# A change to a kernel

A Trainium2 kernel in Tile for eight cores. Each change is traced through the code before it is run; then its result is given, and at the end why.

## The inputs

From the reference program:

~~~python
kernel_name = 'mk_adaln_d1_jaxref_r8_c9245c'
~~~

The reference program's inputs, by name, type and shape, before any split over the cores:

~~~text
L0_attn_x: bfloat16 [4, 256, 256]
L0_attn_Wq: bfloat16 [256, 256]
L0_attn_bq: bfloat16 [256]
L0_attn_Wk: bfloat16 [256, 256]
L0_attn_bk: bfloat16 [256]
L0_attn_Wv: bfloat16 [256, 256]
L0_attn_bv: bfloat16 [256]
L0_attn_Wo: bfloat16 [256, 256]
L0_attn_bo: bfloat16 [256]
L0_ffn_router_weight: bfloat16 [64, 256]
L0_ffn_gate_up_proj: bfloat16 [64, 256, 192]
L0_ffn_down_proj: bfloat16 [64, 96, 256]
L0_c: bfloat16 [4, 256]
L0_wmod: bfloat16 [256, 1536]
~~~

## The kernel

This version passes the check below.

~~~python
import numpy as np
import ml_dtypes
import concourse.bass as bass
import concourse.tile as tile
from concourse import mybir
from concourse.libnrt import PhysicalAddress, get_dma_mask_from_physical, logical_to_physical_core_id
BF = mybir.dt.bfloat16
F32 = mybir.dt.float32
ACT = mybir.ActivationFunctionType
ALU = mybir.AluOpType
AX = mybir.AxisListType
ET = mybir.EngineType
GROUP = [list(range(8))]
def input_shard_spec():
    return {
        "L0_attn_x": (("core_a", "core_b"), None, None),
        "L0_c": (("core_a", "core_b"), None),
    }
def _tables():
    bf = ml_dtypes.bfloat16
    i = np.arange(128)
    ident = np.eye(128)
    tri = np.where(i[None, :] <= i[:, None], 0.0, -1e30)
    ltri = (i[:, None] < i[None, :]).astype(np.float64)
    blk = np.zeros((128, 128))
    blk[i, i // 16] = 1.0
    blk[i, 24 + i // 16] = 1.0
    cst = np.concatenate([tri, tri.T, ltri, -ident, blk, i[:, None] <= i[None, :]], axis=1)
    inv = 1.0 / 10000.0 ** (np.arange(8, dtype=np.float32) / np.float32(8))
    fr = np.arange(256, dtype=np.float32)[:, None] * inv[None, :]
    d = np.arange(128) % 16
    sgn = np.where(np.arange(128) % 2 == 0, -1.0, 1.0)[:, None]
    cos = np.cos(fr)[:, d // 2].T * 0.5
    sin = np.sin(fr)[:, d // 2].T * 0.5 * sgn
    par = (np.arange(128) // 16) % 2
    trig = np.zeros((2, 128, 1024))
    for hf in range(2):
        ca, sa = cos[:, hf * 128:hf * 128 + 128], sin[:, hf * 128:hf * 128 + 128]
        ms = [(par == e)[:, None] for e in range(2)]
        trig[hf] = np.concatenate([ca, cos[:, 0:128], sa, sin[:, 0:128]] + [t_ * m for m in ms for t_ in (ca, sa)], axis=1)
    core = np.zeros((8, 128, 16), np.float32)
    for p in range(8):
        core[p, :, 0] = 0.0 if p % 2 else -1e30
        core[p, :, 1:9] = (np.arange(8) < p)[None, :]
        core[p, :, 9] = p % 2
    return ident.astype(bf), cst.astype(bf), trig.astype(bf), core
def kernel(tc: tile.TileContext, ins: dict, outs: list) -> None:
    nc = tc.nc
    x, c = ins["L0_attn_x"], ins["L0_c"]
    wmod = ins["L0_wmod"]
    out = outs[0]
    id_np, cst_np, trig_np, core_np = _tables()
    id_d = nc.inline_tensor(id_np, name="k_id")
    cst_d = nc.inline_tensor(cst_np, name="k_cst")
    trig_d = nc.inline_tensor(trig_np, name="k_trig")
    core_d = nc.inline_tensor(core_np, name="k_core")
    V, A, P, G, SP = nc.vector, nc.scalar, nc.tensor, nc.gpsimd, nc.sync
    with tc.sbuf_pool(name="sb", bufs=1) as sb, tc.psum_pool(name="ps", bufs=6) as pp, tc.psum_pool(name="p1", bufs=1) as p1, \
            tc.sbuf_pool(name="wk", bufs=3) as wk, \
            tc.manual_schedule(engines={ET.PE, ET.Activation, ET.DVE, ET.Pool, ET.SP}):
        def bank(shape, dt=F32, name="pb"):
            return pp.tile(shape, dt, name=name, tag="bank")
        def S(shape, dt, name):
            return sb.tile(shape, dt, name=name)
        xb = S([128, 2, 256], BF, "xb")
        ident_t = S([128, 128], BF, "ident")
        ident = ident_t[:]
        crow = S([1, 256], BF, "crow")
        wnat = {nm: S([128, 2, 256], BF, "n" + nm) for nm in ("Wq", "Wk", "Wv", "Wo")}
        wm = S([128, 2, 1536], BF, "wm")
        cst = S([128, 6, 128], BF, "cst")
        trig = S([128, 1024], BF, "trig")
        trigk = trig[:, 0:512].rearrange("p (r t) -> p r t", r=2)
        trigq = trig[:, 512:1024].rearrange("p (s r t) -> p s r t", s=2, r=2)
        core = S([128, 16], F32, "core")
        rnat = S([64, 256], BF, "rnat")
        brow = S([2, 256], BF, "brow")
        bro2 = S([2, 256], BF, "bro2")
        brw2 = S([2, 256], BF, "brw2")
        def wsrc(nm):
            return ins["L0_attn_" + nm][:, :].rearrange("(k p) f -> p k f", p=128)
        zt = S([128, 512], BF, "zt")
        V.memset(zt[:], 0.0)
        ones = S([128, 128], BF, "ones")
        V.memset(ones[:], 1.0)
        mhalf = S([128, 1], F32, "mhalf")
        G.memset(mhalf[:], -0.5)
        warm = S([1, 1], F32, "warm")
        A.dma_start(out=crow[:], in_=c[:, :])
        A.dma_start(out=ident, in_=id_d[:, :])
        A.activation(warm[:], zt[0:1, 0:1], ACT.Tanh)
        A.dma_start(out=brow[0:1, :], in_=ins["L0_attn_bk"][:].unsqueeze(0))
        A.dma_start(out=brow[1:2, :], in_=ins["L0_attn_bq"][:].unsqueeze(0))
        SP.dma_start(out=xb[:, 0, :], in_=x[0, 0:128, :])
        SP.dma_start(out=xb[:, 1, :], in_=x[0, 128:256, :])
        SP.dma_start(out=wnat["Wq"][:], in_=wsrc("Wq"))
        SP.dma_start(out=wm[:, :, 0:512], in_=wmod[:, 0:512].rearrange("(k p) f -> p k f", p=128))
        G.dma_start(out=wnat["Wk"][:], in_=wsrc("Wk"))
        G.dma_start(out=bro2[0:1, :], in_=ins["L0_attn_bv"][:].unsqueeze(0))
        vpid = V.partition_id()
        xown = xb[:, bass.ds(vpid % 2, 1), :].squeeze(1)
        pid = SP.partition_id()
        SP.dma_start(out=trig[:], in_=trig_d[bass.ds(pid % 2, 1), :, :].squeeze(0))
        SP.dma_start(out=cst[:], in_=cst_d[:, :].rearrange("p (a b) -> p a b", a=6))
        SP.dma_start(out=wnat["Wv"][:], in_=wsrc("Wv"))
        SP.dma_start(out=core[:], in_=core_d[bass.ds(pid, 1), :, :].squeeze(0))
        SP.dma_start(out=wm[:, :, 512:1536], in_=wmod[:, 512:1536].rearrange("(k p) f -> p k f", p=128))
        SP.dma_start(out=wnat["Wo"][:], in_=wsrc("Wo"))
        SP.dma_start(out=rnat[:], in_=ins["L0_ffn_router_weight"][:, :])
        fy = p1.tile([128, 512], F32, name="fy", tag="y")
        def filler(n, fb=fy):
            for _ in range(n):
                P.matmul(fb[:], zt[:, 0:128], zt[:], start=True, stop=True)
        gu_d = ins["L0_ffn_gate_up_proj"]
        dn_d = ins["L0_ffn_down_proj"]
        NL = 8
        eg = 64 // NL
        gu = [S([128, eg, 2, 2, 96], BF, f"gu{g}") for g in range(NL)]
        dn = S([128, 48, 256], BF, "dn")
        dv = dn_d.rearrange("(g e) (i j) h -> g i e (j h)", e=4, j=3)
        def load_gu(eng, g, parts):
            n = eg // parts
            for i in range(parts):
                es = slice(i * n, i * n + n)
                eng.dma_start(out=gu[g][:, es].rearrange("p e k w i -> p e (k w i)"), in_=gu_d[g * eg + i * n:g * eg + i * n + n, :, :].rearrange("e (p k) f -> p e (k f)", k=2))
        for g in range(NL):
            load_gu(SP, g, 1 if g < 2 else 2)
        def load_dn(eng, a, b):
            for e in range(4):
                eng.dma_start(out=dn[e:128:4, a:b, :].rearrange("p (g j) h -> p g (j h)", j=3), in_=dv[a // 3:b // 3, :, e].rearrange("g i f -> i g f"))
        tri, triT, ltri, nident, blk, keep = (cst[:, i, :] for i in range(6))
        xh = S([128, 2, 256], BF, "xh")
        st = S([128, 3, 6], F32, "st")
        mv = S([128, 3, 2], F32, "mv")
        rs = S([128, 3], F32, "rs")
        ve = S([128, 3], F32, "ve")
        def stats(i, src):
            V.bn_stats(st[:, i, :], src)
            V.bn_aggr(mv[:, i, :], st[:, i, :])
            V.tensor_scalar(ve[:, i:i + 1], mv[:, i, 1:2], 1e-5, None, ALU.add)
            G.tensor_tensor(rs[:, i:i + 1], ve[:, i:i + 1], mhalf[:], ALU.pow)
        filler(5)
        stats(1, xb[:, 0, :])
        cps = bank([128, 2], F32, "cps")
        for k in range(2):
            P.matmul(cps[:, k:k + 1], crow[0:1, k * 128:(k + 1) * 128], ones[0:1, 0:1], start=True, stop=True)
        filler(2)
        cth = S([128, 2], F32, "cth")
        A.activation(cth[:], cps[:], ACT.Tanh, scale=0.5)
        cs2 = S([128, 2], F32, "cs2")
        csf = S([128, 2], F32, "csf")
        csb = S([128, 2, 2], BF, "csb")
        stats(0, xown)
        V.scalar_tensor_tensor(cs2[:], cth[:], 1.0, cps[:], ALU.add, ALU.mult)
        V.tensor_scalar(csb[:, :, 0], cs2[:], 0.5, None, ALU.mult)
        G.tensor_scalar(csf[:], cs2[:], 0.5, None, ALU.mult)
        G.tensor_tensor(csb[:, :, 1], csf[:], csb[:, :, 0], ALU.subtract)
        V.tensor_scalar(xh[:, 1, :], xb[:, 0, :], mv[:, 1, 0:1], rs[:, 1:2], ALU.subtract, ALU.mult)
        V.tensor_scalar(xh[:, 0, :], xown, mv[:, 0, 0:1], rs[:, 0:1], ALU.subtract, ALU.mult)
        b2 = brow[:].rearrange("r (a two) -> r a two", two=2)
        s2 = brw2[:].rearrange("r (a two) -> r a two", two=2)
        G.tensor_copy(s2[:, :, 0], b2[:, :, 1])
        G.tensor_copy(s2[:, :, 1], b2[:, :, 0])
        G.dma_start(out=bro2[1:2, :], in_=ins["L0_attn_bo"][:].unsqueeze(0))
        wT = {nm: S([128, 2, 256], BF, "T" + nm) for nm in ("Wk", "Wq")}
        wR = {nm: S([128, 2, 256], BF, "R" + nm) for nm in ("Wk", "Wq")}
        def wtr(nm):
            ps = bank([128, 2, 256], BF, "t" + nm)
            for o in range(2):
                for k in range(2):
                    P.transpose(ps[:, k, o * 128:(o + 1) * 128], wnat[nm][:, o, k * 128:(k + 1) * 128], ident)
            A.copy(wT[nm][:], ps[:])
            pv = ps[:].rearrange("p k (a two) -> p (k a) two", two=2)
            rv = wR[nm][:].rearrange("p k (a two) -> p (k a) two", two=2)
            A.copy(rv[:, :, 0], pv[:, :, 1])
            A.copy(rv[:, :, 1], pv[:, :, 0])
        mps = p1.tile([128, 12], F32, name="mps", tag="o")
        modc = S([128, 12], F32, "modc")
        def mod_mm(j, base, step, parts=1, dst=mps):
            n = 2 * parts
            for i in range(n):
                k, q = divmod(i, parts)
                P.matmul(dst[:, j:j + 1], wm[:, k, base:base + 127 * step + 1:step], csb[:, k, q:q + 1], start=(i == 0), stop=(i == n - 1))
        wtr("Wk")
        wtr("Wq")
        hps = bank([128, 2, 2, 128], BF, "hps")
        hT = S([128, 2, 2, 128], BF, "hT")
        for b in (1, 0):
            for k in range(2):
                P.transpose(hps[:, k, b, :], xh[:, b, k * 128:(k + 1) * 128], ident)
        for j in range(4):
            mod_mm(j, j * 128, 1)
        V.tensor_copy(modc[:, 0:2], mps[:, 0:2])
        V.tensor_scalar(modc[:, 2:4], mps[:, 2:4], 1.0, None, ALU.add)
        for k in range(2):
            V.tensor_scalar(hT[:, k], hps[:, k], modc[:, 2 + k:3 + k], modc[:, k:k + 1], ALU.mult, ALU.add)
        bps = bank([128, 2, 4], BF, "bps")
        for k in range(2):
            P.transpose(bps[:, k, 0:2], brow[:, k * 128:(k + 1) * 128], ident[0:2, 0:2])
            P.transpose(bps[:, k, 2:4], brw2[:, k * 128:(k + 1) * 128], ident[0:2, 0:2])
        bcol = S([128, 2, 4], F32, "bcol")
        V.tensor_copy(bcol[:], bps[:])
        qx = S([128, 2, 2, 128], BF, "qx")
        kT = S([128, 2, 2, 128], BF, "kT")
        def qk_mm(t):
            os = slice(t * 128, t * 128 + 128)
            kps = bank([128, 2, 256], F32, f"kps{t}")
            qps = bank([128, 2, 128], F32, f"qps{t}")
            for k in range(2):
                for r, w_ in enumerate((wT, wR)):
                    P.matmul(kps[:, r, :], w_["Wk"][:, k, os], hT[:, k].rearrange("p b t -> p (b t)"), start=(k == 0 and r == 0), stop=(k == 1), skip_group_check=True)
            for r, w_ in enumerate((wT, wR)):
                for k in range(2):
                    P.matmul(qps[:, r, :], w_["Wq"][:, k, os], hT[:, k, 0, :], start=(k == 0), stop=(k == 1))
            return kps, qps
        def qk_rope(t, kps, qps):
            qb = wk.tile([128, 2, 128], BF, name=f"qb{t}", tag="qb")
            kt = wk.tile([128, 2, 256], BF, name=f"kt{t}", tag="kt")
            if t == 0:
                for r in range(2):
                    V.scalar_tensor_tensor(kt[:, r, :], kps[:, r, :], bcol[:, t, 2 * r:2 * r + 1], trigk[:, r, :], ALU.add, ALU.mult)
            else:
                kb = wk.tile([128, 2, 256], BF, name=f"kb{t}", tag="kb")
                for r in range(2):
                    A.activation(kb[:, r, :], kps[:, r, :], ACT.Identity, bias=bcol[:, t, 2 * r:2 * r + 1])
                V.tensor_tensor(kt[:], kb[:], trigk, ALU.mult)
            for r in range(2):
                A.activation(qb[:, r, :], qps[:, r, :], ACT.Identity, bias=bcol[:, t, 2 * r + 1:2 * r + 2])
            V.tensor_tensor(kT[:, t].rearrange("p b t -> p (b t)"), kt[:, 0, :], kt[:, 1, :], ALU.add)
            qt = wk.tile([128, 2, 2, 128], BF, name=f"qt{t}", tag="qt")
            V.tensor_tensor(qt[:], qb[:].unsqueeze(1).broadcast_to([128, 2, 2, 128]), trigq, ALU.mult)
            V.tensor_tensor(qx[:, t], qt[:, :, 0, :], qt[:, :, 1, :], ALU.add)
        kq0 = qk_mm(0)
        kq1 = qk_mm(1)
        qk_rope(0, *kq0)
        qk_rope(1, *kq1)
        psv = bank([128, 2, 256], BF, "wtv")
        for o in range(2):
            for k in range(2):
                P.transpose(psv[:, k, o * 128:(o + 1) * 128], wnat["Wv"][:, o, k * 128:(k + 1) * 128], ident)
        wvT = S([128, 2, 256], BF, "wvT")
        A.copy(wvT[:], psv[:])
        filler(5)
        dgs = S([128, 4, 128], BF, "dgs")
        vx = S([128, 2, 16, 17], BF, "vx")
        G.memset(vx[:, 0, :, 16:17], 1.0)
        G.tensor_copy(vx[:, 1, :, 16], core[:, 9:10].broadcast_to([128, 16]))
        def v_mm(b):
            for k in range(2):
                P.matmul(vps[:, b, :], hT[:, k, b, :], wvT[:, k, :], start=(k == 0), stop=(k == 1))
        m4 = S([128, 2, 2, 2, 2, 2], F32, "m4")
        def pass1(t, pr):
            sps = [bank([128, 2, 2, 128], F32, f"sp{t}{pr}{r}") for r in range(2)]
            for s in range(2):
                for r in range(2):
                    rg = 2 * pr + r
                    rows = slice(32 * rg, 32 * rg + 32)
                    P.matmul(sps[r][:, s].rearrange("p b t -> p (b t)"), qx[rows, t, s, :], kT[rows, t].rearrange("p b t -> p (b t)"), start=(s == 0), stop=False, tile_position=(32 * rg, 0), skip_group_check=True)
            for r in range(2):
                P.matmul(sps[r][:, :, 0, :], ident, tri.unsqueeze(1).broadcast_to([128, 2, 128]), start=False, stop=True, skip_group_check=True)
            for r in range(2):
                V.tensor_reduce(m4[:, t, pr, r], sps[r][:], AX.X, ALU.max)
        mpad = [S([128, 128], BF, f"mpad{t}") for t in range(2)]
        mT = [S([128, 128], BF, f"mT{t}") for t in range(2)]
        for t in range(2):
            G.memset(mpad[t][:], 0.0)
        def mmax(t):
            mv_ = m4[:, t].rearrange("p a r s b -> p (a r) s b")
            mp4 = mpad[t][:].rearrange("p (r j) -> p r j", r=4)
            V.scalar_tensor_tensor(mp4[:, :, 0:2], mv_[:, :, :, 1], core[:, 0:1], mv_[:, :, :, 0], ALU.add, ALU.max)
            V.tensor_scalar(mp4[:, :, 2:4], mp4[:, :, 0:2], core[:, 0:1], None, ALU.subtract)
        def mtr(t):
            mtp = bank([128, 128], BF, f"mtp{t}")
            P.transpose(mtp[:], mpad[t][:], ident)
            V.tensor_copy(mT[t][:], mtp[:])
        pT = S([128, 2, 4, 2, 2, 128], BF, "pT")
        def pass2(t, pr):
            sps = [bank([128, 2, 2, 128], F32, f"st{t}{pr}{r}") for r in range(2)]
            for b in range(2):
                for s in range(2):
                    for r in range(2):
                        rg = 2 * pr + r
                        rows = slice(32 * rg, 32 * rg + 32)
                        P.matmul(sps[r][:, b, s, :], kT[rows, t, b, :], qx[rows, t, s, :], start=(b == 0 and s == 0), stop=False, tile_position=(32 * rg, 0), skip_group_check=True)
            for b in range(2):
                for s in range(2):
                    for r in range(2):
                        rg = 2 * pr + r
                        rows = slice(32 * rg, 32 * rg + 32)
                        col = 32 * rg + 2 * b + s
                        P.matmul(sps[r][:, b, s, :], nident[rows, col:col + 1].broadcast_to([32, 128]), mT[t][rows, :], start=False, stop=False, tile_position=(32 * rg, 0), skip_group_check=True)
            for r in range(2):
                rg = 2 * pr + r
                P.matmul(sps[r][:, 0], ident, triT.unsqueeze(1).broadcast_to([128, 2, 128]), start=False, stop=True, skip_group_check=True)
                A.activation(pT[:, t, rg].rearrange("p b s q -> p (b s q)"), sps[r][:].rearrange("p b s q -> p (b s q)"), ACT.Exp)
        def direct(t, pr, masked):
            sps = [bank([128, 2, 2, 128], F32, f"sd{t}{pr}{r}") for r in range(2)]
            for b in range(2):
                for s in range(2):
                    for r in range(2):
                        rg = 2 * pr + r
                        rows = slice(32 * rg, 32 * rg + 32)
                        P.matmul(sps[r][:, b, s, :], kT[rows, t, b, :], qx[rows, t, s, :], start=(b == 0 and s == 0), stop=not masked, tile_position=(32 * rg, 0), skip_group_check=True)
            for r in range(2):
                rg = 2 * pr + r
                if masked:
                    P.matmul(sps[r][:, 0], ident, triT.unsqueeze(1).broadcast_to([128, 2, 128]), start=False, stop=True, skip_group_check=True)
                A.activation(pT[:, t, rg].rearrange("p b s q -> p (b s q)"), sps[r][:].rearrange("p b s q -> p (b s q)"), ACT.Exp)
        def mask(t, pr, eng=V):
            pv = pT[:, t, 2 * pr:2 * pr + 2, 0]
            eng.tensor_tensor(pv, pv, keep.unsqueeze(1).unsqueeze(1).broadcast_to([128, 2, 2, 128]), ALU.mult)
        sq = S([128, 2, 4, 128], BF, "sq")
        mx2 = S([16, 2], F32, "mx2")
        okt = S([16, 1], BF, "okt")
        oki = S([1, 1], mybir.dt.int32, "oki")
        ops_ = []
        rec = S([128, 16], F32, "rec")
        ob = S([128, 16, 16], BF, "ob")
        oT = S([128, 2, 128], BF, "oT")
        def av_mm(t):
            ops_.append(bank([128, 8, 17], F32, f"ops{t}"))
            for rg in range(4):
                for s in range(2):
                    h = t * 8 + rg * 2 + s
                    for b in range(2):
                        P.matmul(ops_[t][:, h - 8 * t, :], pT[:, t, rg, b, s, :], vx[:, b, h, :], start=(b == 0), stop=(b == 1))
        def av_rec(t):
            hs = slice(8 * t, 8 * t + 8)
            V.reciprocal(rec[:, hs], ops_[t][:, :, 16])
        def av_norm(t):
            hs = slice(8 * t, 8 * t + 8)
            V.tensor_tensor(ob[:, hs, :], ops_[t][:, :, 0:16], rec[:, hs].unsqueeze(2).broadcast_to([128, 8, 16]), ALU.mult)
        def av_flip(t, eng=None):
            otp = bank([128, 128], BF, f"otp{t}")
            P.transpose(otp[:], ob[:, 8 * t:8 * t + 8, :].rearrange("p h d -> p (h d)"), ident)
            if eng is None:
                V.tensor_copy(oT[:, t, :], otp[:])
            else:
                eng.copy(oT[:, t, :], otp[:])
        for t, eng in ((0, G), (1, V)):
            eng.tensor_tensor(sq[:, t, 2:4, :], kT[:, t], kT[:, t], ALU.mult)
            eng.tensor_tensor(sq[:, t, 0:2, :], qx[:, t], qx[:, t], ALU.mult)
        fin = S([128, 8, 256], BF, "fin")
        G.memset(fin[:], 0.0)
        direct(0, 0, False)
        direct(0, 1, False)
        for j in range(4):
            mod_mm(4 + j, (512 if j < 2 else 1280) + (j % 2) * 128, 1, parts=2)
        for k in range(2):
            P.matmul(mps[:, 8 + 2 * k:10 + 2 * k], bro2[:, k * 128:(k + 1) * 128], ident[0:2, 0:2], start=True, stop=True)
        bcb = S([128, 2, 2], BF, "bcb")
        filler(1)
        sg4 = S([128, 4], F32, "sg4")
        ab4 = S([128, 4], F32, "ab4")
        gcol = S([128, 4], F32, "gcol")
        xo = S([128, 256], BF, "xo")
        V.tensor_copy(xo[:], xown)
        V.tensor_scalar(sg4[:], mps[:, 4:8], 0.0, -0.5, ALU.is_ge, ALU.add)
        V.scalar_tensor_tensor(ab4[:], sg4[:], 4.0, mps[:, 4:8], ALU.mult, ALU.mult)
        V.scalar_tensor_tensor(gcol[:], ab4[:], 0.5, sg4[:], ALU.max, ALU.mult)
        V.tensor_copy(bcb[:].rearrange("p k b -> p (k b)"), mps[:, 8:12])
        nb = bank([16, 3, 128], F32, "nb")
        for t in range(2):
            for i in range(2):
                P.matmul(nb[:, 0, :], blk[:, 16 * t:16 * t + 16], sq[:, t, i, :], start=(t == 0 and i == 0), stop=(t == 1), skip_group_check=True)
            P.matmul(nb[:, 1:3, :], blk[:, 16 * t:16 * t + 16], sq[:, t, 2:4, :], start=False, stop=(t == 1), skip_group_check=True)
        V.tensor_reduce(mx2[:, 0:1], nb[:, 0, :], AX.X, ALU.max)
        V.tensor_reduce(mx2[:, 1:2], nb[:, 1:3, :], AX.XY, ALU.max)
        V.tensor_scalar(okt[:], mx2[:, 0:1], mx2[:, 1:2], 6400.0, ALU.mult, ALU.is_le)
        direct(1, 0, False)
        vps = bank([128, 2, 256], F32, "vps")
        v_mm(0)
        v_mm(1)
        direct(1, 1, True)
        okp = bank([1, 2], F32, "okp")
        P.matmul(okp[:, 0:1], ones[0:16, 0:1], okt[:], start=True, stop=True)
        filler(1)
        for o in range(2):
            G.tensor_scalar(dgs[:, o, :], ident, gcol[:, o:o + 1], None, ALU.mult)
        wops = p1.tile([128, 2, 256], F32, name="wops", tag="o")
        for k in range(2):
            for o in range(2):
                P.matmul(wops[:, k, o * 128:(o + 1) * 128], wnat["Wo"][:, o, k * 128:(k + 1) * 128], dgs[:, o, :], start=True, stop=True)
        mask(0, 0)
        mask(0, 1)
        V.tensor_copy(vx[:, 0, :, 0:16], vps[:, 0].rearrange("p (h d) -> p h d", h=16))
        V.tensor_copy(oki[:], okp[:, 0:1])
        V.tensor_scalar(vx[:, 1, :, 0:16], vps[:, 1].rearrange("p (h d) -> p h d", h=16), core[:, 9:10], None, ALU.mult)
        mask(1, 0, G)
        for o in range(2, 4):
            G.tensor_scalar(dgs[:, o, :], ident, gcol[:, o:o + 1], None, ALU.mult)
        identf = S([128, 128], F32, "identf")
        G.tensor_copy(identf[:], ident)
        corb = S([1, 8], BF, "corb")
        G.tensor_copy(corb[:], core[0:1, 1:9])
        TG = (2, 3, 4, 7, 8, 9, 10, 11, 13, 15)
        gT = S([128, 10, 2, 2, 3, 128], BF, "gT")
        def regroup(g, eng, ms=slice(0, 4)):
            gt, el = divmod(4 * g, eg)
            src = gu[gt][:, el:el + 4].rearrange("p e k w (a j) -> p (k w) j a e", j=3)
            dst = gT[:, TG.index(g)].rearrange("p k w j (a e) -> p (k w) j a e", e=4)
            (A.copy if eng is A else eng.tensor_copy)(dst[:, ms], src[:, ms])
        def regroup2(g, eng, half):
            regroup(g, eng, slice(2 * half, 2 * half + 2))
        NI = [g for g in range(16) if g not in TG]
        sel = S([64, 10, 32, 4], BF, "sel")
        for a, b, g in ((0, 3, 2), (3, 8, 7), (8, 9, 13), (9, 10, 15)):
            G.tensor_copy(sel[:, a:b], ident[0:64, 4 * g:4 * (g + b - a)].rearrange("p (g e) -> p g e", e=4).unsqueeze(2).broadcast_to([64, b - a, 32, 4]))
        engs = (ET.PE, ET.Activation, ET.DVE)
        nok = nc.values_load(oki[0:1, 0:1], engines=engs)
        with tc.If(nok != 16, preferred_fallthrough_block=False):
            for t in range(2):
                for pr in range(2):
                    pass1(t, pr)
                mmax(t)
                mtr(t)
                for pr in range(2):
                    pass2(t, pr)
        aps = p1.tile([128, 256], F32, name="aps", tag="y")
        P.matmul(aps[:], ident, xo[:], start=True, stop=False, skip_group_check=True)
        woT = S([128, 2, 256], BF, "woT")
        A.copy(woT[:], wops[:])
        av_mm(0)
        av_rec(0)
        av_norm(0)
        av_mm(1)
        av_rec(1)
        av_norm(1)
        for k in range(2):
            P.matmul(aps[:], bcb[:, k, 0:1].broadcast_to([128, 128]), woT[:, k, :], start=False, stop=False, skip_group_check=True)
        av_flip(0)
        for o in range(2):
            P.matmul(aps[:, o * 128:(o + 1) * 128], bcb[:, o, 1:2].broadcast_to([128, 128]), dgs[:, o, :], start=False, stop=False, skip_group_check=True)
        av_flip(1)
        P.matmul(aps[:], oT[:, 0, :], woT[:, 0, :], start=False, stop=False, skip_group_check=True)
        P.matmul(aps[:], oT[:, 1, :], woT[:, 1, :], start=False, stop=True, skip_group_check=True)
        rps = bank([128, 2, 64], BF, "rps")
        for k in range(2):
            P.transpose(rps[:, k, :], rnat[:, k:k + 255:2], ident[0:64, 0:64])
        A.activation(warm[:], zt[0:1, 0:1], ACT.Silu)
        regroup2(2, A, 0)
        regroup2(4, A, 0)
        regroup2(4, A, 1)
        x1 = S([128, 256], F32, "x1")
        fb = bank([128, 512], F32, "fill")
        filler(4, fb)
        gbp = bank([128, 256], F32, "gbp")
        for o in range(2):
            P.matmul(gbp[:, o * 128:(o + 1) * 128], ones[:], dgs[:, 2 + o, :], start=True, stop=True)
        mps2 = bank([128, 4], F32, "mps2")
        for j in range(4):
            mod_mm(j, (768 if j < 2 else 1024) + (j % 2), 2, dst=mps2)
        rwT = S([128, 2, 64], F32, "rwT")
        gb = S([128, 256], F32, "gb")
        A.copy(modc[:, 8:10], mps2[:, 0:2])
        A.activation(modc[:, 10:12], mps2[:, 2:4], ACT.Copy, bias=1.0)
        A.copy(rwT[:], rps[:])
        A.copy(gb[:], gbp[:])
        regroup2(3, V, 0)
        stats(2, aps[:])
        xc = S([128, 256], F32, "xc")
        V.tensor_scalar(xc[:], aps[:], mv[:, 2, 0:1], None, ALU.subtract)
        A.copy(x1[:], aps[:])
        regroup2(2, A, 1)
        dr = S([128, 128], F32, "dr")
        V.tensor_scalar(dr[:], identf[:], rs[:, 2:3], None, ALU.mult)
        regroup2(3, V, 1)
        h2ps = [bank([128, 128], F32, f"h2ps{k}") for k in range(2)]
        h2b = S([128, 2, 128], BF, "h2b")
        h2f = S([128, 2, 128], F32, "h2f")
        for k in range(2):
            P.matmul(h2ps[k][:], xc[:, k:k + 255:2], dr[:], start=True, stop=True)
        for k in range(2):
            V.scalar_tensor_tensor(h2b[:, k, :], h2ps[k][:], modc[:, 10 + k:11 + k], modc[:, 8 + k:9 + k].broadcast_to([128, 128]), ALU.mult, ALU.add)
        for k in (1, 0):
            A.activation(h2f[:, k, :], h2ps[k][:], ACT.Identity, scale=modc[:, 10 + k:11 + k], bias=modc[:, 8 + k:9 + k])
        hU = S([128, 6, 96, 4], BF, "hU")
        hW = S([128, 6, 96, 4], BF, "hW")
        hWT = S([128, 48, 128], BF, "hWT")
        wtb = S([128, 16, 4], BF, "wtb")
        yps = ypb = None
        wbs = S([128, 10, 128], BF, "wbs")
        def gate_up_t(g):
            i = TG.index(g)
            gp = bank([128, 3, 128], F32, f"gp{g}")
            up = bank([128, 3, 128], F32, f"up{g}")
            for w, dst in enumerate((gp, up)):
                for j in range(3):
                    for k in range(2):
                        P.matmul(dst[:, j, :], gT[:, i, k, w, j, :], h2b[:, k, :], start=(k == 0), stop=(k == 1))
            sg = wk.tile([128, 3, 128], BF, name=f"sgt{g}", tag="sg")
            A.activation(sg[:], gp[:], ACT.Silu)
            V.tensor_tensor(hWT[:, 3 * g:3 * g + 3, :], sg[:], up[:], ALU.mult)
        def weigh_t(g):
            i = TG.index(g)
            V.tensor_tensor(hWT[:, 3 * g:3 * g + 3, :], hWT[:, 3 * g:3 * g + 3, :], wbs[:, i].unsqueeze(1).broadcast_to([128, 3, 128]), ALU.mult)
        def gate_up(g):
            if g in TG:
                return gate_up_t(g)
            gp = bank([128, 4, 96], F32, f"gp{g}")
            up = bank([128, 4, 96], F32, f"up{g}")
            gt, el = divmod(4 * g, eg)
            for k in range(2):
                for w, dst in enumerate((gp, up)):
                    P.matmul(dst[:], h2b[:, k, :], gu[gt][:, el:el + 4, k, w, :], start=(k == 0), stop=(k == 1))
            sg = wk.tile([128, 4, 96], BF, name=f"sg{g}", tag="sg")
            A.activation(sg[:], gp[:], ACT.Silu)
            V.tensor_tensor(hU[:, NI.index(g)].rearrange("p (j a) e -> p e a j", j=3), sg[:].rearrange("p e (a j) -> p e a j", j=3), up[:].rearrange("p e (a j) -> p e a j", j=3), ALU.mult)
        def weigh(g, eng=V):
            if g in TG:
                return weigh_t(g)
            eng.tensor_tensor(hW[:, NI.index(g)], hU[:, NI.index(g)], wtb[:, g, :].unsqueeze(1).broadcast_to([128, 96, 4]), ALU.mult)
        def flip(g):
            pt = bank([128, 3, 128], BF, f"pt{g}")
            flat = hW[:, NI.index(g)].rearrange("p i e -> p (i e)")
            for j in range(3):
                P.transpose(pt[:, j, :], flat[:, j * 128:(j + 1) * 128], ident)
            A.copy(hWT[:, 3 * g:3 * g + 3, :], pt[:])
        LAST = (12, 13, 14)
        def down(g):
            for j in range(3 * g, 3 * g + 3):
                P.matmul(yps[:], hWT[:, j, :], dn[:, j, :], start=(j == 24), stop=(j == 23))
        lg = S([128, 64], F32, "lg")
        m8 = S([128, 8], F32, "m8")
        lg2 = S([128, 64], F32, "lg2")
        msk = S([128, 64], BF, "msk")
        nmx = S([128, 1], F32, "nmx")
        cnt = S([1, 64], BF, "cnt")
        call = S([1, 8, 64], BF, "call")
        th = S([128, 64], F32, "th")
        om = S([128, 64], F32, "om")
        em = S([128, 64], F32, "em")
        den = S([128, 1], F32, "den")
        gate_up(0)
        gate_up(1)
        lps = p1.tile([128, 64], F32, name="lps", tag="o")
        for k in range(2):
            P.matmul(lps[:], h2f[:, k, :], rwT[:, k, :], start=(k == 0), stop=(k == 1))
        V.tensor_copy(lg[:], lps[:])
        V.max(m8[:], lg[:])
        gate_up(2)
        regroup2(9, A, 0)
        V.match_replace(lg2[:], m8[:], lg[:], -3e38)
        V.tensor_scalar(nmx[:], m8[:, 0:1], -0.5, None, ALU.mult)
        V.tensor_tensor(msk[:], lg2[:], lg[:], ALU.is_lt)
        gate_up(3)
        regroup2(9, A, 1)
        A.activation(th[:], lg[:], ACT.Tanh, bias=nmx[:], scale=0.5)
        gate_up(4)
        cps2 = p1.tile([1, 64], F32, name="cps2", tag="o")
        P.matmul(cps2[:], ones[:, 0:1], msk[:], start=True, stop=True)
        V.tensor_copy(cnt[:], cps2[:])
        regroup(7, G)
        regroup(8, G)
        regroup(11, G)
        with tc.collective(replica_groups=GROUP, shared_outs=[call[:]], sems=1) as cc:
            (recv,) = cc.sems
            inc = cc.remote_dma_broadcast_einops(call[:], cnt[:], remote_sem=recv, repeat="R p f -> S p R f")
            cc.wait_inc(recv, inc, acquire=[call[:]])
        V.tensor_scalar(om[:], th[:], -1.0, 1.0, ALU.mult, ALU.add)
        regroup(15, G)
        V.tensor_copy(dn[0:1, 24, 0:1], om[0:1, 0:1])
        for a, b in ((24, 36), (36, 48), (0, 12), (12, 24)):
            load_dn(SP, a, b)
        gate_up(5)
        regroup2(10, A, 0)
        V.reciprocal(om[:], om[:])
        gate_up(6)
        regroup2(10, A, 1)
        V.scalar_tensor_tensor(em[:], th[:], 1.0, om[:], ALU.add, ALU.mult)
        gate_up(7)
        V.scalar_tensor_tensor(em[:], em[:], 1.0, msk[:], ALU.mult, ALU.mult, accum_out=den[:])
        gate_up(8)
        V.reciprocal(den[:], den[:])
        gate_up(9)
        regroup2(13, A, 0)
        V.tensor_scalar(em[:], em[:], den[:], None, ALU.mult)
        dns = S([128, 9, 256], BF, "dns")
        for j in range(9):
            G.tensor_tensor(dns[:, j, :], dn[:, 36 + j, :], gb[:], ALU.mult)
        gate_up(10)
        regroup2(13, A, 1)
        pps = p1.tile([128, 64], F32, name="pps", tag="o")
        P.matmul(pps[:], ltri, msk[:], start=True, stop=False)
        for r in range(8):
            P.matmul(pps[:], corb[0:1, r:r + 1].broadcast_to([1, 128]), call[0:1, r, :], start=False, stop=(r == 7))
        V.scalar_tensor_tensor(wtb[:].rearrange("p g e -> p (g e)"), pps[:], 127.5, em[:], ALU.is_lt, ALU.mult)
        yps = p1.tile([128, 256], F32, name="yps", tag="y")
        ypb = [p1.tile([128, 128], F32, name="ypb0", tag="o"), None]
        weigh(0)
        weigh(1)
        gate_up(11)
        weigh(5)
        wTp = bank([64, 128], BF, "wTp")
        P.transpose(wTp[:], wtb[:].rearrange("p g e -> p (g e)"), ident)
        wTs = S([64, 128], BF, "wTs")
        A.copy(wTs[:], wTp[:])
        gate_up(12)
        weigh(6)
        wbp = [bank([128, 4, 128], F32, f"wbp{n}") for n in range(3)]
        for i in (4, 0, 5, 1, 6, 2, 7, 3, 8, 9):
            rows = slice(0, 32) if TG[i] < 8 else slice(32, 64)
            P.matmul(wbp[i // 4][:, i % 4, :], sel[rows, i].rearrange("p a e -> p (a e)"), wTs[rows, :], start=True, stop=True, tile_position=(rows.start, 0))
        A.copy(wbs[:, 4:8], wbp[1][:])
        gate_up(13)
        weigh(8)
        weigh(9)
        weigh(12)
        A.copy(wbs[:, 8:10], wbp[2][:, 0:2])
        flip(0)
        gate_up(14)
        weigh(10)
        weigh(11)
        flip(1)
        gate_up(15)
        weigh(15)
        flip(5)
        A.copy(wbs[:, 0:4], wbp[0][:])
        down(8)
        done = [9, 10, 11, 15, 0, 1, 2, 3, 4, 5, 6, 7]
        flips = [6, 12, 14]
        ahead = [14, 2, 3, 4, 7, 13]
        for g in flips:
            for _ in range(2):
                if ahead:
                    weigh(ahead.pop(0))
            flip(g)
            down(done.pop(0))
        for g in done:
            down(g)
        ypb[1] = bank([128, 128], F32, "ypb1")
        for h in range(2):
            for j in range(9):
                P.matmul(ypb[h][:], hWT[:, 36 + j, :], dns[:, j, h * 128:(h + 1) * 128], start=(j == 0), stop=(j == 8))
        z = S([128, 256], F32, "z")
        V.tensor_tensor(z[:], yps[:], gb[:], ALU.mult)
        V.tensor_tensor(z[:], z[:], x1[:], ALU.add)
        x2 = S([128, 256], BF, "x2")
        for h in range(2):
            V.tensor_tensor(x2[:, h * 128:(h + 1) * 128], ypb[h][:], z[:, h * 128:(h + 1) * 128], ALU.add)
        ov = out.rearrange("b (s t) f -> t (b s) f", s=2)
        SP.dma_start(out=ov[:, 0, :], in_=x2[:])
        with tc.collective(replica_groups=GROUP, shared_outs=[fin[:]], sems=1) as cc:
            (recv,) = cc.sems
            for arm in tc.SwitchCoreId([ET.Pool]):
                rank = arm.logical % 8
                node4 = arm.node_id_4
                root = logical_to_physical_core_id(arm.logical - rank, node4, trn_type="TRN2")
                pa = PhysicalAddress.from_phys(root)
                mask = get_dma_mask_from_physical(arm.pa.phys, root)
                if rank:
                    cc.remote_dma(fin[:, rank, :], x2[:], remote_sem=recv, pid=pa.pnc, routing_id=pa.rid, dma_engine_mask=mask)
                else:
                    cc.wait_entry_barrier(synchronizes=[fin[:]])
                    total = 0
                    for r in range(1, 8):
                        src = logical_to_physical_core_id(arm.logical + r, node4, trn_type="TRN2")
                        total += bin(get_dma_mask_from_physical(src, root)).count("1")
                    cc.wait_inc(recv, total, acquire=[fin[:]])
        SP.dma_start(out=ov[:, 1:4, :], in_=fin[:, 1:4, :])
        A.dma_start(out=ov[:, 4:8, :], in_=fin[:, 4:8, :])
~~~

## The check

Each version is built for the chip and then run in the instruction-level simulator with its race detector on. The run must end, and the outputs must be finite and agree with the reference within bounds. A version can fail by a data race, a semaphore race, a deadlock, NaN or inf, wrong values, a read of memory that it has not written, or a refusal by the build. The simulator fills memory that was never written with NaN and refuses most reads of bytes that still belong to an earlier tile. Tile gives a tile its slot at its first write; tiles of one tag take their slots in the order in which the code first writes them, while other ready work may be reordered; a deadlock over slots is found when the kernel is built.

## Change 1, to the kernel above

~~~diff
--- before.py
+++ after.py
@@ -393,8 +393,8 @@
         G.tensor_copy(identf[:], ident)
         corb = S([1, 8], BF, "corb")
         G.tensor_copy(corb[:], core[0:1, 1:9])
-        TG = (2, 3, 4, 7, 8, 9, 10, 11, 13, 15)
-        gT = S([128, 10, 2, 2, 3, 128], BF, "gT")
+        TG = (2, 3, 4, 5, 6, 7, 8, 9, 10, 11, 13, 15)
+        gT = S([128, 12, 2, 2, 3, 128], BF, "gT")
         def regroup(g, eng, ms=slice(0, 4)):
             gt, el = divmod(4 * g, eg)
             src = gu[gt][:, el:el + 4].rearrange("p e k w (a j) -> p (k w) j a e", j=3)
@@ -403,8 +403,8 @@
         def regroup2(g, eng, half):
             regroup(g, eng, slice(2 * half, 2 * half + 2))
         NI = [g for g in range(16) if g not in TG]
-        sel = S([64, 10, 32, 4], BF, "sel")
-        for a, b, g in ((0, 3, 2), (3, 8, 7), (8, 9, 13), (9, 10, 15)):
+        sel = S([64, 12, 32, 4], BF, "sel")
+        for a, b, g in ((0, 10, 2), (10, 11, 13), (11, 12, 15)):
             G.tensor_copy(sel[:, a:b], ident[0:64, 4 * g:4 * (g + b - a)].rearrange("p (g e) -> p g e", e=4).unsqueeze(2).broadcast_to([64, b - a, 32, 4]))
         engs = (ET.PE, ET.Activation, ET.DVE)
         nok = nc.values_load(oki[0:1, 0:1], engines=engs)
@@ -474,12 +474,12 @@
             V.scalar_tensor_tensor(h2b[:, k, :], h2ps[k][:], modc[:, 10 + k:11 + k], modc[:, 8 + k:9 + k].broadcast_to([128, 128]), ALU.mult, ALU.add)
         for k in (1, 0):
             A.activation(h2f[:, k, :], h2ps[k][:], ACT.Identity, scale=modc[:, 10 + k:11 + k], bias=modc[:, 8 + k:9 + k])
-        hU = S([128, 6, 96, 4], BF, "hU")
-        hW = S([128, 6, 96, 4], BF, "hW")
+        hU = S([128, 4, 96, 4], BF, "hU")
+        hW = hU
         hWT = S([128, 48, 128], BF, "hWT")
         wtb = S([128, 16, 4], BF, "wtb")
         yps = ypb = None
-        wbs = S([128, 10, 128], BF, "wbs")
+        wbs = S([128, 12, 128], BF, "wbs")
         def gate_up_t(g):
             i = TG.index(g)
             gp = bank([128, 3, 128], F32, f"gp{g}")
@@ -531,8 +531,11 @@
         om = S([128, 64], F32, "om")
         em = S([128, 64], F32, "em")
         den = S([128, 1], F32, "den")
+        regroup2(5, V, 0)
+        regroup2(5, V, 1)
         gate_up(0)
         gate_up(1)
+        regroup2(6, V, 0)
         lps = p1.tile([128, 64], F32, name="lps", tag="o")
         for k in range(2):
             P.matmul(lps[:], h2f[:, k, :], rwT[:, k, :], start=(k == 0), stop=(k == 1))
@@ -544,6 +547,7 @@
         V.tensor_scalar(nmx[:], m8[:, 0:1], -0.5, None, ALU.mult)
         V.tensor_tensor(msk[:], lg2[:], lg[:], ALU.is_lt)
         gate_up(3)
+        regroup2(6, V, 1)
         regroup2(9, A, 1)
         A.activation(th[:], lg[:], ACT.Tanh, bias=nmx[:], scale=0.5)
         gate_up(4)
@@ -590,15 +594,13 @@
         weigh(0)
         weigh(1)
         gate_up(11)
-        weigh(5)
         wTp = bank([64, 128], BF, "wTp")
         P.transpose(wTp[:], wtb[:].rearrange("p g e -> p (g e)"), ident)
         wTs = S([64, 128], BF, "wTs")
         A.copy(wTs[:], wTp[:])
         gate_up(12)
-        weigh(6)
         wbp = [bank([128, 4, 128], F32, f"wbp{n}") for n in range(3)]
-        for i in (4, 0, 5, 1, 6, 2, 7, 3, 8, 9):
+        for i in (6, 0, 7, 1, 8, 4, 9, 5, 10, 2, 11, 3):
             rows = slice(0, 32) if TG[i] < 8 else slice(32, 64)
             P.matmul(wbp[i // 4][:, i % 4, :], sel[rows, i].rearrange("p a e -> p (a e)"), wTs[rows, :], start=True, stop=True, tile_position=(rows.start, 0))
         A.copy(wbs[:, 4:8], wbp[1][:])
@@ -606,7 +608,7 @@
         weigh(8)
         weigh(9)
         weigh(12)
-        A.copy(wbs[:, 8:10], wbp[2][:, 0:2])
+        A.copy(wbs[:, 8:12], wbp[2][:])
         flip(0)
         gate_up(14)
         weigh(10)
@@ -614,18 +616,14 @@
         flip(1)
         gate_up(15)
         weigh(15)
-        flip(5)
+        weigh(14)
+        flip(12)
         A.copy(wbs[:, 0:4], wbp[0][:])
         down(8)
+        flip(14)
         done = [9, 10, 11, 15, 0, 1, 2, 3, 4, 5, 6, 7]
-        flips = [6, 12, 14]
-        ahead = [14, 2, 3, 4, 7, 13]
-        for g in flips:
-            for _ in range(2):
-                if ahead:
-                    weigh(ahead.pop(0))
-            flip(g)
-            down(done.pop(0))
+        for g in (2, 3, 4, 5, 6, 7, 13):
+            weigh(g)
         for g in done:
             down(g)
         ypb[1] = bank([128, 128], F32, "ypb1")
~~~

### Trace

1. The diff, in order.
- `TG` gains 5 and 6. `gT` goes from 10 to 12 groups, `sel` from 10 to 12, and the `sel` fill loop has three ranges.
- `hU` shrinks to 4 groups and `hW = hU`. `wbs` grows to 12.
- Four new `regroup2` calls on V, for groups 5 and 6.
- `weigh(5)` and `weigh(6)` leave their old places. The `wbp` loop gets a new order over 12 indices in three PSUM tiles of tag "bank". The second copy becomes `wbs[:, 8:12]`.
- The tail flips 12 and 14 directly and weighs 2, 3, 4, 5, 6, 7, 13 in a row.

2. Index maps. `TG.index` gives 2→0, 3→1, 4→2, 5→3, 6→4, 7→5, 8→6, 9→7, 10→8, 11→9, 13→10, 15→11. `NI` is [0, 1, 12, 14], four entries, matching `hU`. Sel range (0,10,2) reads ident columns 8 to 48, which are groups 2 to 11. (10,11,13) reads 52 to 56 and (11,12,15) reads 60 to 64. Every slot is filled with its own experts' columns.

3. Space. `gT` adds 2·3072 = 6144 B per partition, `sel` 512, `wbs` 512. `hU` and `hW` drop from 2·4608 to 3072, a saving of 6144, so growth is 1024 B. Is the pool near the limit? Running sums in bytes: inputs, weights, tables and constants through `ones` 19008; `gu` 49152 → 68160; `dn` 24576 → 92736; `xh`, `wT`, `wR` 5120 → 97856; `hT`, `qx`, `kT`, `wvT`, `dgs` 5120, `vx` 1088, `m4` 128, `mpad` and `mT` 1024 → 105216; `pT` 8192, `sq` 2048, `rec`, `ob`, `oT` 1088, `fin` 4096, `xo` and `identf` 1024 → 121664; `gT` 36864, `sel` 3072 → 161600; `woT` through `h2f` 6656 → 168256; `hU` 3072, `hWT` 12288, `wtb` 128, `wbs` 3072 → 186816; router tiles 2560, `dns` 4608, `wTs`, `z`, `x2` 1792 → 195776. `wk` adds 3·(512+1024+1024+1024+768) = 13056 → 208832. About 25 small tiles at 32 to 96 B add near 1000, giving about 209.8 kB. The limit is about 208 KiB = 212992 B. Roughly 3 kB remains.

4. New regroups. `regroup2(5, V, 0)` has gt, el = divmod(20, 8) = (2, 4), so it reads `gu[2][:, 4:8]`. Group 6 reads `gu[3][:, 0:4]`. Their loads are early `load_gu(SP, ...)` calls that depend on no V work, so V cannot wait in a circle. The operand form is that of `regroup2(3, V, 0)`: SBUF, bf16, four free dims. Both halves precede `gate_up(5)` and `gate_up(6)`, so `gT[:, 3]` and `gT[:, 4]` are written before PE reads them.

5. In-place `hW = hU`. Does `eng.tensor_tensor(hW[...], hU[...], wtb...)` lose data? Input and output have the same element order, and the op has two inputs, so the split 2×_2P stream that the Trainium skill warns of for overlapping operands is unavailable. Each element is read and then rewritten at its own place. `flip` reads after `weigh` by tracked dependency. The aliasing closes clean.

6. Are weights present? `weigh(8)`, `weigh(9)` use wbs 6 and 7, from `wbs[:, 4:8]`, copied earlier. `weigh(10)`, `weigh(11)`, `weigh(15)` use 8, 9, 11, from `wbs[:, 8:12]`. `weigh(2..5)` use 0 to 3, copied after `flip(12)` and before those weighs. `weigh(6)`, `weigh(7)`, `weigh(13)` use 4, 5, 10. `weigh(14)` follows `gate_up(14)`. Every read has an earlier writer.

7. Accumulation. `down(8)` issues j=24 first with start, then 9, 10, 11, 15, 0..7 ending at j=23 with stop. Groups 12, 13, 14 go to `ypb`; 12 and 14 are flipped, 13 weighed. The sum is complete.

8. Bank slots. First writes run gp11, up11, wTp, gp12, up12, wbp1, wbp0, wbp2, gp13, up13, pt0, gp14, up14, pt1, gp15, up15, pt12, pt14. Up to pt12 this has the former count, with pt12 in place of pt5. `wbp[0]` still frees at `A.copy(wbs[:, 0:4], wbp[0][:])` after the pt12 copy. pt12 needs only `weigh(12)`, issued much earlier on V. pt14 needs `weigh(14)`, which needs `gate_up(14)`. No cycle appears.

9. Row tiles in `wbp`. `rows = slice(0, 32) if TG[i] < 8 else slice(32, 64)`, with `tile_position=(rows.start, 0)`. Now i=0..5 (groups 2 to 7) use row tile 0 and i=6..11 use row tile 32; the bank is i//4. Formerly i=0..3 were low and i=4..9 high, so bank 0 held only row tile 0 and banks 1 and 2 only row tile 32. Now bank 1 holds i=4, 5 from row tile 0 and i=6, 7 from row tile 32.

10. Does anything order them? The sequence is 6 (b1, r32), 0 (b0, r0), 7 (b1, r32), 1 (b0, r0), 8 (b2, r32), 4 (b1, r0), 9 (b2, r32), 5 (b1, r0). Pair 7 and 4 are the nearest writers of bank 1 from different row tiles. All four quadrants are written by each, since M is 128. The disjoint columns (i%4 = 3 and 0) do not help, because the bank is the unit. No semaphore or reader on another engine stands between them: the `wbs[:, 4:8]` copy comes only after the loop. The Trainium skill's PSUM page says different row tiles may not access one bank at the same time and leaves synchronisation to software.

11. Does the spacing close it? 8 shares row tile 32 with 7, and matmuls start and finish in program order, so 4 starts after 8 starts, and 8 waits for its rows. In time the writes of 7 may well be over before 4 writes. That is a spacing argument, not a wait. Tile gives two TensorE instructions queue order only, which is not counted as enough across row tiles; its rule is one PSUM tile per row tile. The `direct` code keeps that rule with a separate `sps[r]` per row group. The suspicion remains open against the new code.

12. Weighing. Indices, weights, aliasing, slots and space hold. The one departure is bank 1 of `wbp`, written from two row tiles with only issue order between 7 and 4. A checker that treats row tiles as concurrent should report a PSUM bank conflict there on every run; one that accepts in-order matmuls would let it through and the kernel would then pass. The forecast is the bank conflict, with real doubt from the interleaved order.

Verdict before the run: it fails with a data race (chance of passing: 44 in 100).

### Result

The version failed with a data race.

~~~text
concourse.bass_interp.WorkerRaceCondition: Worker process crashed during simulation: 1 (exit code 1), 2 (exit code 1), 3 (exit code 1), 4 (exit code 1), 5 (exit code 1), 6 (exit code 1), 7 (exit code 1), 8 (exit code 1)
Worker 1 raised bass_rust.PsumBankConflict: PSUM bank conflict (core 0): PE WRITE(wbp1_1009) and the earlier PE WRITE(wbp1_1009) both use PSUM bank 0, partitions 0-31, and nothing orders them: the earlier instruction is PE instruction #664 and engine PE is only synchronized with PE instructions through #650. PSUM collision: two Tensor Engine matmuls from different row tiles (stationary operands at SBUF partitions 32 and 0, tiling mode 32x128) write the same PSUM bank quadrant (partitions 0-127 and 0-127) without ordering. The PE array runs different row tiles of one tiling mode concurrently; o [cut]
Prior Instruction I-1013 :  PE Matmult out=[dt.float32@wbp1_1009_set+384:[[512, 128], [1, 128]]] in=[dt.bfloat16@wTs_997_set+4096:[[128, 32], [1, 128]], dt.bfloat16@sel_458_set+50048:[[1536, 32], [1, 128]]] start_tensor_calc=True stop_tensor_calc=True tile_size=(32, 128) tile_position=(32, 0) ldweights=False  layer=timed_kernel
Current Instruction I-1016 :  PE Matmult out=[dt.float32@wbp1_1009_set:[[512, 128], [1, 128]]] in=[dt.bfloat16@wTs_997_set:[[128, 32], [1, 128]], dt.bfloat16@sel_458_set+512:[[1536, 32], [1, 128]]] start_tensor_calc=True stop_tensor_calc=True tile_size=(32, 128) tile_position=(0, 0) ldweights=False  layer=timed_kernel
Prior Instruction Traceback:
File "kernel.py", line 605, in kernel
P.matmul(wbp[i // 4][:, i % 4, :], sel[rows, i].rearrange("p a e -> p (a e)"), wTs[rows, :], start=True, stop=True, tile_position=(rows.start, 0))
~~~

## Trying a fix

Steps 9 to 11 found it: instructions I-1013 (`wbp1` offset 384, `sel` 50048: i=7, row tile 32) and I-1016 (offset 0, `sel` 512: i=4, row tile 0) share a bank. A repair must give every `wbp` matmul one row tile; six low and six high groups cannot split over three banks.

~~~diff
--- before.py
+++ after.py
@@ -602,6 +602,5 @@
         wbp = [bank([128, 4, 128], F32, f"wbp{n}") for n in range(3)]
         for i in (6, 0, 7, 1, 8, 4, 9, 5, 10, 2, 11, 3):
-            rows = slice(0, 32) if TG[i] < 8 else slice(32, 64)
-            P.matmul(wbp[i // 4][:, i % 4, :], sel[rows, i].rearrange("p a e -> p (a e)"), wTs[rows, :], start=True, stop=True, tile_position=(rows.start, 0))
+            P.matmul(wbp[i // 4][:, i % 4, :], sel[:, i].rearrange("p a e -> p (a e)"), wTs[:], start=True, stop=True)
         A.copy(wbs[:, 4:8], wbp[1][:])
         gate_up(13)
~~~

All twelve matmuls now contract over the 64 rows from partition 0, so no two row tiles meet in a bank and queue order is enough. `sel` is filled over all 64 rows from `ident`, so the extra rows add finite weights times zero and the values stand. No tile, slot or byte is added. The remaining risk is a later fault, in the new tail or the in-place `hW = hU`, that this conflict hid; steps 4 to 8 hold against it. Chance of passing: 90 in 100.

The patched version passed the check.

The pass confirms that one row tile for all of `wbp` clears the conflict and that nothing behind it fails; the patched version was not run on a chip. It cures the fault. It gives up the overlap of row tiles 0 and 32; the whole change stays. "A repair must give every `wbp` matmul one row tile" is too strong: a fourth PSUM tile, with low and high groups kept apart, would also keep row tiles 0 and 32 out of one bank.

## Why change 1 failed

Two TensorE matmuls from different row tiles of one tiling mode may not write one PSUM bank quadrant without ordering; issue order on PE is not that ordering. The message states it, and the Trainium skill's PSUM page measured a collision error for it on trn2. Before the change `TG[3]` was 7, so the boundary between low and high groups fell at i=4, exactly where `i // 4` moves to the next bank. Whether the two writes overlap in time on a chip is not run.

The trace in hindsight. The forecast was right. Steps 9 to 11 decided it: step 9 found the mix in bank 1, step 10 named the pair, step 11 refused spacing as order.

Step 12's "would let it through and the kernel would then pass" was a guess when written; the patched version's pass bears out its second half, that nothing else in the change fails the check. Its doubt over in-order matmuls is settled by the message. Step 3's total of "about 209.8 kB" rests on an estimate of small tiles; the build reached simulation, so space was no obstacle.

To carry over. When a change reorders or lengthens a list that selects both a row tile and a PSUM tile, list for each bank which row tiles write it; interleaved TensorE issue order is no ordering between different row tiles of one tiling mode in one bank quadrant.
